# A change to a kernel

A Trainium2 kernel in raw Bass. Each change is traced through the code before it is run; then its result is given, and at the end why.

## The inputs

From the reference program:

~~~python
kernel_name = 'mk_conv_preact_d4_conv_nhwc256_r2_0079f7'
~~~

The reference program's inputs, by name, type and shape:

~~~text
x: float32 [4, 96, 96, 128]
L0_conv_W_qkv: float32 [128, 384]
L0_conv_b_qkv: float32 [384]
L0_conv_W_proj: float32 [128, 128]
L0_conv_b_proj: float32 [128]
L1_conv_w: float32 [3, 3, 4, 128]
L1_conv_b: float32 [128]
L1_conv_gamma: float32 [128]
L1_conv_beta: float32 [128]
L2_conv_w1: float32 [1, 1, 128, 32]
L2_conv_b1: float32 [1, 1, 1, 32]
L2_conv_w2: float32 [3, 3, 128, 32]
L2_conv_b2: float32 [1, 1, 1, 32]
L2_conv_w3: float32 [1, 1, 128, 1]
L2_conv_b3: float32 [1, 1, 1, 1]
L3_conv_w1: float32 [1, 1, 128, 32]
L3_conv_b1: float32 [1, 1, 1, 32]
L3_conv_w2: float32 [3, 3, 128, 32]
L3_conv_b2: float32 [1, 1, 1, 32]
L3_conv_w3: float32 [1, 1, 128, 1]
L3_conv_b3: float32 [1, 1, 1, 1]
~~~

## The kernel

This version passes the check below. Parts that the changes do not touch are left out, as marked.

~~~python
from contextlib import ExitStack
import numpy as np
import concourse.bass as bass
from concourse import mybir
F32 = mybir.dt.float32
F32R = mybir.dt.float32r
ALU = mybir.AluOpType
ACT = mybir.ActivationFunctionType
AX = mybir.AxisListType
P = 128
SIDE = 96
IMG = SIDE * SIDE
BANK = 512
HEADS, HD, WIN = 8, 16, 64
# ... lines 15 to 19 left out
TR = 4
TILE = TR * SIDE
TILES = IMG // TILE
# ... lines 23 to 26 left out
def constants(images):
# ... lines 28 to 31 left out
    rows, own = np.arange(OUT_P), np.arange(2 * P - CB)
    out[:OUT_P, C_SAME:C_SAME + OUT_P] = (rows[:, None] % CB == rows[None] % CB) / np.float32(FIT)
    out[:OUT_P, C_OWN:C_END] = (rows[:, None] % CB == own[None] - (P - CB)) / np.float32(FIT)
# ... lines 35 to 50 left out
def wait(eng, sem, n):
    if not isinstance(n, int) or n > 0:
        eng.wait_ge(sem, n)
# ... lines 54 to 60 left out
class Shared:
    def __init__(self, nc, ctx, images):
# ... lines 63 to 66 left out
        self.stats = self.sb(ctx, "stats", [P, max(images * BLOCKS_C * 24, TILE)])
# ... lines 68 to 71 left out
    def sb(self, ctx, name, shape, dt=F32):
        return ctx.enter_context(self.nc.sbuf_tensor(name, shape, dt))
# ... lines 74 to 82 left out
def split_product(nc, out, w_hi, w_lo, x_hi, x_lo, start=True, stop=True):
    nc.tensor.matmul(out, w_hi, x_hi, start=start, stop=False)
    nc.tensor.matmul(out, w_hi, x_lo, start=False, stop=False)
    return nc.tensor.matmul(out, w_lo, x_hi, start=False, stop=stop)
def as_f32(ap):
    return ap.bitcast(F32)
# ... lines 89 to 91 left out
def load_stage(sh, x_dram, const_dram):
    nc = sh.nc
    rounds = sh.tokens // (LOAD_RING * LOAD_T * P)
    with ExitStack() as ctx:
# ... lines 96 to 98 left out
        turned, kept, counted = sh.sem("load_turned"), sh.sem("load_kept"), sh.sem("load_counted")
# ... lines 100 to 125 left out
        def _(act):
            act.sem_inc(kept, CHUNKS)
            with act.Fori(0, rounds) as g:
                for n in range(CHUNKS):
                    chunk = g * CHUNKS + n
                    act.wait_ge(turned, chunk + 1 + CHUNKS)
                    nc.scalar.activation(sh.x[:, bass.ds(chunk * BANK, BANK)], sh.bank[n][:, :],
                                         ACT.Copy).then_inc(kept, 1)
        @block.vector
        def _(dve):
            with dve.Fori(0, rounds) as g:
                for n in range(CHUNKS):
                    chunk = g * CHUNKS + n
                    dve.wait_ge(kept, chunk + 1 + CHUNKS)
                    nc.vector.bn_stats(sh.stats[:, bass.ds(chunk * 6, 6)],
                                       sh.x[:, bass.ds(chunk * BANK, BANK)]).then_inc(counted, 1)
# ... lines 142 to 149 left out
def group_norm_stage(sh, tag, chunks, centre_only=False):
    nc, B = sh.nc, sh.images
    with ExitStack() as ctx:
# ... lines 153 to 170 left out
        def _(dve):
# ... lines 172 to 177 left out
            link(nc.vector.tensor_tensor(t1[:, :], t3[:, :], sh.gshift[:, 0:B], ALU.subtract))
# ... lines 179 to 205 left out
def attention_stage(sh, w_dram, b_dram, tables_dram, x_rows):
    nc, B = sh.nc, sh.images
    with ExitStack() as ctx:
# ... lines 209 to 225 left out
        top = [sh.sb(ctx, f"at_top{p}", [P, HEADS]) for p in range(2)]
# ... lines 227 to 231 left out
        s = {n: sh.sem(f"at_{n}") for n in (
            "w_in", "w_hi", "w_lo", "bv_done", "b_out", "zeroed", "xn", "xn_hi", "xn_lo", "v", "k",
            "qk", "k_turned", "q_kept", "q_turned",
            "q_r", "k_r", "v_bd", "scores", "limited", "top", "shifted", "exped", "summed", "inv",
            "normed", "turned", "copied", "pv", "o_buf", "projected", "added",
            "counted", "gathered")}
# ... lines 238 to 276 left out
        def _(pool):
# ... lines 278 to 281 left out
            def split_x(q, i):
                pool.wait_ge(s["xn"], q + 1)
                pool.wait_ge(s["xn_hi"], q + 1)
                nc.gpsimd.tensor_tensor(xn_lo[i][:, :], xn[i][:, :], as_f32(xn_hi[i][:, :]),
                                        ALU.subtract).then_inc(s["xn_lo"], 1)
# ... lines 287 to 292 left out
            def rotate_q(q, i):
                pool.wait_ge(s["q_kept"], q + 1)
                for m, at in ((0, T_CQ), (1, T_SQ)):
                    grid = turn[m][:, :].rearrange("p (w n) -> p w n", w=4)
                    last = nc.gpsimd.tensor_tensor(
                        grid, grid, tables[:, at:at + WIN].unsqueeze(1).broadcast_to([P, 4, WIN]), ALU.mult)
# ... lines 299 to 323 left out
        def _(act):
            act.wait_ge(s["w_in"], 48)
            nc.scalar.activation(w_hi[:, :], w[:, 0:4 * P], ACT.Copy).then_inc(s["w_hi"], 1)
# ... lines 327 to 329 left out
            def normalise_x(q, i, image, col):
                wait(act, s["qk"], q - 1)
                wait(act, s["v"], q - 1)
# ... lines 333 to 336 left out
            def keep_v(q, k):
# ... lines 338 to 340 left out
                for half in range(2):
                    rows = slice(WIN * half, WIN * (half + 1))
                    out = v_bd[k][rows, :, :, HD * half:HD * (half + 1)]
                    last = nc.scalar.activation(
                        out, ps_v[rows, :].rearrange("p (w h d) -> p w h d", w=4, d=HD), ACT.Copy)
                last.then_inc(s["v_bd"], 1)
            def keep_q(q):
                act.wait_ge(s["qk"], q + 1)
                wait(act, s["q_r"], q)
# ... lines 350 to 353 left out
            def keep_o(n, half, j):
# ... lines 355 to 358 left out
                for e in range(2):
                    src = ps_o[:, 2 * WIN * e:2 * WIN * (e + 1)].rearrange("p (f i j) -> p i j f", f=2, j=8)
                    last = nc.scalar.activation(o[:, :, e, col:col + inside, :], src[:, :, 0:inside, :],
                                                ACT.Copy)
                    if inside < 8:
                        last = nc.scalar.activation(o[:, :, e, 0:8 - inside, :], src[:, :, inside:8, :],
                                                    ACT.Copy)
# ... lines 366 to 388 left out
            def turn_back(n, p):
                act.wait_ge(s["turned"], n * 2 + p + 5)
                act.wait_ge(s["pv"], n + 1)
                nc.scalar.activation(prob_t[p][:, :, :], ps_t[p][:, :].rearrange("p (h n) -> p h n", h=4),
                                     ACT.Copy).then_inc(s["copied"], 1)
# ... lines 394 to 400 left out
        def _(dve):
            dve.wait_ge(s["w_hi"], 1)
            nc.vector.tensor_tensor(w_lo[:, :], w[:, 0:4 * P], as_f32(w_hi[:, :]),
                                    ALU.subtract).then_inc(s["w_lo"], 1)
# ... lines 405 to 408 left out
            def turn_k(q):
                dve.wait_ge(s["k"], q + 1)
                wait(dve, s["k_r"], q)
# ... lines 412 to 418 left out
            def step(n, j, row):
                i = j % 2
                dve.wait_ge(s["scores"], n + 1)
                for p in range(2):
# ... lines 423 to 431 left out
                    nc.vector.reduce_max(top[p][:, :].rearrange("p (b h) -> p b h", b=2), src, AX.X)\
                        .then_inc(s["top"], 1)
                    dve.wait_ge(s["top"], 2 * n + p + 1)
                    nc.vector.tensor_tensor(
                        out, src, top[p][:, :].rearrange("p (b h) -> p b h", b=2).unsqueeze(3).broadcast_to(split),
                        ALU.subtract).then_inc(s["shifted"], 1)
# ... lines 438 to 445 left out
            def add_projection(row, i):
# ... lines 447 to 449 left out
                xt = sh.x[:, bass.ds(t * TILE, TILE)]
                nc.vector.scalar_tensor_tensor(xt, ps_p[:, 0:TILE], b_out[:, 0:1], xt,
                                               ALU.add, ALU.add).then_inc(s["added"], 1)
                dve.wait_ge(s["added"], p + 2)
                nc.vector.bn_stats(sh.stats[:, bass.ds(t * 6, 6)], xt).then_inc(s["counted"], 1)
# ... lines 455 to 462 left out
        def _(pe):
# ... lines 464 to 470 left out
            def project_in(q, i):
                pe.wait_ge(s["xn_hi"], q + 1)
                pe.wait_ge(s["xn_lo"], q + 1)
                wait(pe, s["k_turned"], q)
                wait(pe, s["q_kept"], q)
                for m in (2, 3, 0, 1):
                    out = (ps_q, ps_k)[m // 2][:, m % 2 * QUAD:(m % 2 + 1) * QUAD]
                    cols = slice(m * P, (m + 1) * P)
                    last = split_product(nc, out, w_hi[:, cols], w_lo[:, cols], xn_hi[i][:, :],
# ... lines 480 to 482 left out
            def project_v(q, i):
                pe.wait_ge(s["xn"], q + 1)
                wait(pe, s["v_bd"], q)
# ... lines 486 to 494 left out
            def score(n, i):
# ... lines 496 to 498 left out
                for wdw in range(4):
                    p = wdw // 2
                    rows = slice(WIN * (wdw % 2), WIN * (wdw % 2 + 1))
                    for half in range(2):
                        heads = slice(P // 2 * half, P // 2 * (half + 1))
                        last = nc.tensor.matmul(
                            ps_s[rows, half, QUAD * p:QUAD * (p + 1)].rearrange("p (h m) -> p h m", m=WIN),
# ... lines 506 to 534 left out
            def project(row, i):
                pe.wait_ge(s["o_buf"], row.number * ROW_STEPS + 1)
                pe.wait_ge(s["added"], row.number * 4 - 3 + i)
                nc.tensor.matmul(ps_p[:, 0:TILE], w_p, o_buf[1 - row.half][:, i * TILE:(i + 1) * TILE],
# ... lines 539 to 556 left out
FIT = 6
SPAN = FIT + 2
CB = 16
BLOCKS_C = P // CB
GROUPS = SIDE // FIT
HALF = GROUPS // 2
ROW_AT = (0, 1, 7, 2, 3, 4, 5, 6)
OUT_P = FIT * CB
# ... lines 565 to 567 left out
def row_copy(sh, x_rows, b, n):
# ... lines 569 to 571 left out
    top = FIT * g0 - 1 + r
    if n >= SPAN:
        g0, g1, top = (0, 1, 0) if r == 0 else (GROUPS - 1, GROUPS, SIDE - 1)
    return (x_rows[b, ROW_AT.index(r), :, g0:g1, :], image[:, top:top + FIT * (g1 - g0 - 1) + 1:FIT, :])
def conv1_stage(sh, w_dram, b_dram, x_rows, y_dram):
# ... lines 577 to 580 left out
    with ExitStack() as ctx:
# ... lines 582 to 593 left out
        s = {n: sh.sem(f"c1_{n}") for n in (
            "w_in", "b_in", "gathered", "w_hi", "w_lo", "chain", "picked", "spread", "tables", "zeroed", "padded", "hi", "lo",
            "conv", "y_kept", "counted")}
# ... lines 597 to 604 left out
        def _(sp):
            sp.dma_start(w, w_dram).then_inc(s["w_in"], 16)
            sp.dma_start(bias[:, :], b_dram).then_inc(s["b_in"], 16)
            def load(u):
# ... lines 609 to 611 left out
                if u >= 2:
                    sp.wait_ge(s["lo"], 2 * (u - 1))
# ... lines 614 to 632 left out
        def _(pool):
            nc.gpsimd.memset(as_f32(ring_hi[:, :, :, :]), 0.0)
            nc.gpsimd.memset(as_f32(ring_lo[:, :, :, :]), 0.0).then_inc(s["zeroed"], 1)
            pool.wait_ge(s["zeroed"], 1)
            pool.wait_ge(s["tables"], 1)
            for u in range(units):
                pool.wait_ge(x_in[u % 2], 16 * (u // 2 + 1))
                for n, (r, g) in enumerate(((0, 0), (SPAN - 1, GROUPS - 1))):
                    part = slice(CB * ROW_AT.index(r), CB * (ROW_AT.index(r) + 1))
                    wait(pool, s["padded"], 2 * u + n)
# ... lines 643 to 645 left out
        def _(act):
            act.wait_ge(s["w_in"], 16)
            for cb in range(BLOCKS_C):
                nc.scalar.activation(w_hi[:, cb], w[:, cb], ACT.Copy).then_inc(s["w_hi"], 1)
# ... lines 650 to 652 left out
            def hi(h):
# ... lines 654 to 659 left out
                wait(act, s["conv"], 2 * (h - C1_RING + 1))
                nc.scalar.activation(ring_hi[:, h % C1_RING, :, 1:1 + SIDE],
                                     raw[:, u % 2, h % 2 * HALF:(h % 2 + 1) * HALF, :], ACT.Identity,
                                     bias=minus[:, column(u)]).then_inc(s["hi"], 1)
            def keep_y(t):
                u, g = t // 4, t % 4 * 4
                act.wait_ge(s["conv"], t + 1)
                if t % 4 == 0:
                    act.wait_ge(s["w_lo"], BLOCKS_C)
                    if u >= 2:
                        act.wait_ge(y_out[u % 2], 16 * (u // 2))
                        act.wait_ge(s["counted"], 4 * (u - 1))
                b, cb = where(u)
                nc.scalar.activation(y[0:OUT_P, u % 2, g:g + 4, :],
                                     sh.bank[t % C1_BANKS][0:OUT_P, 0:TILE].rearrange("p (g c) -> p g c", c=SIDE),
                                     ACT.Identity, scale=scale[0:OUT_P, column(u)],
                                     bias=bias[:, cb:cb + 1]).then_inc(s["y_kept"], 1)
            hi(0)
            hi(1)
            for h in range(halves):
                hi(h + 2)
# ... lines 681 to 683 left out
        def _(dve):
# ... lines 685 to 692 left out
            for cb in range(BLOCKS_C):
                dve.wait_ge(s["w_hi"], cb + 1)
                nc.vector.tensor_tensor(w_lo[:, cb], w[:, cb], as_f32(w_hi[:, cb]), ALU.subtract)\
                    .then_inc(s["w_lo"], 1)
            def lo(h):
# ... lines 698 to 700 left out
                dve.wait_ge(s["hi"], h + 1)
                nc.vector.scalar_tensor_tensor(
                    ring_lo[:, h % C1_RING, :, 1:1 + SIDE], raw[:, u % 2, h % 2 * HALF:(h % 2 + 1) * HALF, :],
                    minus[:, column(u)], as_f32(ring_hi[:, h % C1_RING, :, 1:1 + SIDE]),
                    ALU.add, ALU.subtract).then_inc(s["lo"], 1)
            def count(t):
# ... lines 707 to 710 left out
                nc.vector.bn_stats(sh.stats[0:OUT_P, at * 6:(at + 1) * 6],
                                   y[0:OUT_P, u % 2, g:g + 4, :].rearrange("p g c -> p (g c)"))\
                    .then_inc(s["counted"], 1)
            lo(0)
            lo(1)
            for h in range(halves):
                lo(h + 2)
# ... lines 718 to 720 left out
        def _(pe):
# ... lines 722 to 728 left out
            for t in range(tiles):
# ... lines 730 to 733 left out
                pe.wait_ge(s["hi"], h + 1)
                pe.wait_ge(s["lo"], h + 1)
                wait(pe, s["y_kept"], t - C1_BANKS + 1)
                out = sh.bank[t % C1_BANKS][0:OUT_P, 0:TILE].rearrange("p (g c) -> p g c", c=SIDE)
                for dx in range(3):
                    at = (slice(None), h % C1_RING, slice(t % 2 * 4, t % 2 * 4 + 4), slice(dx, dx + SIDE))
                    last = split_product(nc, out, w_hi[:, cb, dx, :], w_lo[:, cb, dx, :], ring_hi[at], ring_lo[at],
                                         start=dx == 0, stop=dx == 2)
                last.then_inc(s["conv"], 1)
APPLY_G = GROUPS // 2
def batch_norm_stage(sh, gb_dram, y_dram, x_dram):
# ... lines 745 to 747 left out
    rows = APPLY_G * FIT
    per_half = rows // TR
    per_block = B * 4
    with ExitStack() as ctx:
# ... lines 752 to 757 left out
        s = {n: sh.sem(f"bn_{n}") for n in (
            "gb_in", "chain", "averaged", "asked", "rooted", "ready", "relu", "by_pool", "by_dve", "counted",
# ... lines 760 to 768 left out
        def rows_of(n):
            m, i = n // FIT, n % FIT
            return sh.x[:, m * rows * SIDE:(m + 1) * rows * SIDE]\
                .rearrange("p (g i c) -> p g i c", i=FIT, c=SIDE)[:, :, i, :]
        @block.sync
        def _(sp):
# ... lines 775 to 781 left out
            for m in range(halves):
                added(sp, m)
                at = slice(m * rows * SIDE, (m + 1) * rows * SIDE)
# ... lines 785 to 816 left out
        def _(dve):
# ... lines 818 to 823 left out
            link(nc.vector.tensor_tensor(mean[:, :], mean[:, :], both[:, :, 0], ALU.subtract))
# ... lines 825 to 835 left out
            nc.vector.tensor_tensor(shift[:, :], gb[:, 1:2], t1[:, :], ALU.subtract).then_inc(s["ready"], 1)
            for n in range(chunks):
                if not by_pool(n):
                    dve.wait_ge(s["relu"], n + 1)
                    nc.vector.tensor_tensor(rows_of(n), rows_of(n), y[:, n // FIT % 3, n % FIT, :, :], ALU.add)\
                        .then_inc(s["by_dve"], 1)
                if n % FIT == FIT - 1:
                    m = n // FIT
                    added(dve, m)
                    for t in range(m * per_half, (m + 1) * per_half):
                        nc.vector.bn_stats(sh.stats[:, t * 6:(t + 1) * 6],
                                           sh.x[:, t * TILE:(t + 1) * TILE]).then_inc(s["counted"], 1)
W_1, W_1B, W_B1, W_B2, W_3R, W_3C, W_B3, W_E, W_D, W_H, W_END = (
    0, 32, 160, 161, 162, 290, 291, 292, 1156, 2308, 3460)
STRIP_T = 4
STRIP = STRIP_T * TILE
STRIP_ROWS = STRIP_T * TR
IMG_STRIPS = TILES // STRIP_T
BLOCKS = 4
Z_BANKS = 5
X_RING = 9
A_RING = 2
A_F = 8
OLD_RING = (2, 3, 4)
R_RING = (5, 3, 3, 2)
ROWS_RING = 2
TURN_LAG = 22
TILE_LEAD = 5
STENCIL = [(i, dx) for i in (0, 1, 2, 3, -1, 4) for dx in range(3)]
PARTS = (STENCIL[:4], STENCIL[4:11], STENCIL[11:])
def block_rows(i):
    return slice(32 * i, 32 * (i + 1))
def stack_stage(sh, tag, w_dram, x_dram, out_dram=None):
    nc = sh.nc
    strips = sh.images * IMG_STRIPS
    tiles = strips * STRIP_T
    with ExitStack() as ctx:
# ... lines 873 to 879 stand in the diff
        b2, bias1, scale1, shift3 = sb("b2", [P, 1]), *(sb(n, [P, sh.images]) for n in ("bias1", "scale1", "shift3"))
# ... lines 881 to 887 stand in the diff
        relu = [sh.sem(f"{tag}_relu{q}") for q in range(BLOCKS)]
        x_in = [sh.sem(f"{tag}_x_in{i}") for i in range(3)]
        x_out = [sh.sem(f"{tag}_x_out{i}") for i in range(2)]
        old_in = [[sh.sem(f"{tag}_old{q}_in{i}") for i in range(2)] for q in range(3)]
        rows_in = [[sh.sem(f"{tag}_rows{q}_in{i}") for i in range(2)] for q in range(BLOCKS)]
        if out_dram is not None:
            s.update({n: sh.sem(f"{tag}_{n}") for n in ("out_turned", "out_kept")})
        with ExitStack() as prep:
            w = sh.sb(prep, f"{tag}_w", [P, W_END])
            d = sh.sb(prep, f"{tag}_d", [32, 4, P + 1])
            d0, d1, d2, m1 = (sh.sb(prep, f"{tag}_d{i}", [P, P]) for i in range(4))
            m1_f = sh.sb(prep, f"{tag}_m1_f", [P, sh.images, P])
            c1, c3 = sh.sb(prep, f"{tag}_c1", [P, 1]), sh.sb(prep, f"{tag}_c3", [P, 1])
            bias_ps = sh.bank[5][:, 0:sh.images]
            weights = [(hi, lo, w[:, at:at + n].rearrange("p (i t m) -> p i t m", i=3, t=3))
                       for hi, lo, at, n in ((d_hi, d_lo, W_D, 9 * P), (h_hi, h_lo, W_H, 9 * P))]
            weights.append((e_hi, e_lo, w[:, W_E:W_E + 27 * 32].rearrange("p (t m) -> p t m", t=3)))
            block = prep.enter_context(nc.Block())
            @block.sync
            def _(sp):
                sp.dma_start(w[:, :], w_dram).then_inc(s["w_in"], 16)
            @block.tensor
            def _(pe):
                pe.wait_ge(s["w_in"], 16)
                nc.tensor.transpose(sh.bank[0][0:32, 0:P], w[:, W_1:W_1 + 32],
                                    sh.const[:, C_ID:C_ID + P]).then_inc(s["pe_chain"], 1)
                for i in range(3):
                    pe.wait_ge(s["chain"], 2 + 2 * i)
                    nc.tensor.matmul(sh.bank[1 + i][0:32, 0:P + 1], w[0:32, W_1B + 32 * i:W_1B + 32 * (i + 1)],
                                     d[:, i, :], start=True, stop=True).then_inc(s["pe_chain"], 1)
                pe.wait_ge(s["chain"], 8)
                for i in range(4):
                    last = nc.tensor.transpose(sh.bank[4][:, 32 * i:32 * (i + 1)], d[:, i, 0:P],
                                               sh.const[0:32, C_ID:C_ID + 32])
                last.then_inc(s["pe_chain"], 1)
                pe.wait_ge(s["chain"], 13)
                nc.tensor.matmul(bias_ps, m1[:, :], sh.gshift[:, 0:sh.images], start=True,
                                 stop=True).then_inc(s["pe_chain"], 1)
            @block.vector
            def _(dve):
                link = Chain(dve, s["chain"])
                dve.wait_ge(s["w_in"], 16)
                dve.wait_ge(s["pe_chain"], 1)
                link(nc.vector.tensor_copy(d[:, 0, 0:P], sh.bank[0][0:32, 0:P]))
                link(nc.vector.tensor_copy(d[:, 0, P:P + 1], w[0:32, W_B1:W_B1 + 1]))
                for i in range(3):
                    dve.wait_ge(s["pe_chain"], 2 + i)
                    link(nc.vector.tensor_tensor(d[:, i + 1, :], d[:, i, :], sh.bank[1 + i][0:32, 0:P + 1], ALU.add))
                    own = slice(32 * i, 32 * (i + 1))
                    link(nc.vector.tensor_tensor(d[:, i + 1, own], d[:, i + 1, own], d[:, 0, own], ALU.subtract))
                for i in range(4):
                    link(nc.vector.tensor_copy(c1[32 * i:32 * (i + 1), :], d[:, i, P:P + 1]))
                dve.wait_ge(s["pe_chain"], 5)
                link(nc.vector.tensor_copy(m1[:, :], sh.bank[4][:, 0:P]))
                for b in range(sh.images):
                    link(nc.vector.tensor_scalar(m1_f[:, b, :], m1[:, :], sh.gscale[:, b:b + 1], None, ALU.mult))
                link(nc.vector.tensor_copy(m1_hi[:, :, :], m1_f[:, :, :]))
                link(nc.vector.tensor_tensor(m1_lo[:, :, :], m1_f[:, :, :], as_f32(m1_hi[:, :, :]), ALU.subtract))
                dve.wait_ge(s["pe_chain"], 6)
                link(nc.vector.tensor_scalar(bias1[:, :], bias_ps, c1[:, 0:1], None, ALU.add))
                w3 = w[:, W_3R:W_3R + P - 1]
                link(nc.vector.memset(d0[:, 0:1], 1.0))
                link(nc.vector.tensor_scalar(d0[:, 1:P], w3, 1.0, None, ALU.add))
                link(nc.vector.memset(d1[:, 0:1], 0.0))
                link(nc.vector.scalar_tensor_tensor(d1[:, 1:P], w3, -1.0, sh.const[:, C_ID:C_ID + P - 1],
# ... lines 953 to 960 stand in the diff
                link(nc.vector.tensor_tensor(d2[:, :], d2[:, :], sh.const[:, C_ID:C_ID + P], ALU.mult))
                link(nc.vector.reduce_sum(c3[:, :], d2[:, :], AX.X))
                link(nc.vector.tensor_scalar(scale1[:, :], sh.gscale[:, 0:sh.images], 1.0, None, ALU.add))
                link(nc.vector.tensor_scalar(shift3[:, :], sh.gshift[:, 0:sh.images], c3[:, 0:1], None, ALU.add))
                link(nc.vector.tensor_copy(b2[:, :], w[:, W_B2:W_B2 + 1]))
                link(nc.vector.memset(zero[:, :], 0.0))
                dve.wait_ge(s["split"], 1)
                for hi, lo, src in weights:
                    link(nc.vector.tensor_tensor(lo[:], src, as_f32(hi[:]), ALU.subtract))
                for i in (1, 2):
                    link(nc.vector.memset(as_f32(h_lo[block_rows(i), :, :, :]), 0.0))
            @block.scalar
            def _(act):
                act.wait_ge(s["w_in"], 16)
                for hi, lo, src in weights:
                    last = nc.scalar.activation(hi[:], src, ACT.Copy)
                last.then_inc(s["split"], 1)
        x = sb("x", [P, X_RING, STRIP])
        x_hi, x_lo = ([sb(f"x_{n}{i}", [P, TILE], F32R) for i in range(2)] for n in ("hi", "lo"))
        a_f = sb("a_f", [P, A_F // STRIP_T, STRIP_ROWS, SIDE])
        a_hi, a_lo = (sb(f"ring_a_{n}", [P, A_RING, STRIP_ROWS + 2, PITCH], F32R) for n in ("hi", "lo"))
        old = [sb(f"old{q}", [P, OLD_RING[q], TILE]) for q in range(3)]
        delta = sb("delta", [P, 2, TILE])
        z_hi, z_lo = ([sb(f"ring_z{i}_{n}", [P, 2 * STRIP_T, PITCH], F32R) for i in range(3)] for n in ("hi", "lo"))
# ... lines 985 to 991 stand in the diff
        def grid(ap):
            return ap.rearrange("p (g c) -> p g c", c=SIDE)
        def acc(k):
            return ps_z[k % Z_BANKS][:, 0:TILE]
        def first(k):
            return k % IMG_STRIPS == 0
        def final(k):
            return k % IMG_STRIPS == IMG_STRIPS - 1
        def image(k):
            return slice(k // IMG_STRIPS, k // IMG_STRIPS + 1)
        def x_tile(t):
            return x[:, t // STRIP_T % X_RING, t % STRIP_T * TILE:(t % STRIP_T + 1) * TILE]
        def groups(k):
            return STRIP_T * (k % 2), STRIP_T * (k % 2) + STRIP_T
        def neighbours(k):
            lo, hi = groups(k)
            up = [] if first(k) else [((k - 1) % 2, slice(0, STRIP_T - 1), slice(groups(k - 1)[0] + 1, groups(k - 1)[1])),
                                      ((k - 1) % 2, slice(STRIP_T - 1, STRIP_T), slice(lo, lo + 1))]
            if not first(k) and k % 2:
                up = [((k - 1) % 2, slice(0, STRIP_T), slice(1, STRIP_T + 1))]
            if final(k):
                up += [(k % 2, slice(0, STRIP_T - 1), slice(lo + 1, hi)), (k % 2, slice(STRIP_T - 1, STRIP_T), None)]
            if k % 2:
                down = [(1, slice(0, STRIP_T), slice(lo - 1, hi - 1))]
            else:
                before = None if first(k) else slice(2 * STRIP_T - 1, 2 * STRIP_T)
                down = [(0, slice(1, STRIP_T), slice(lo, hi - 1)), (0, slice(0, 1), before)]
            return up, down
        def has(k):
            return 0 <= k < strips
        def has_tile(t):
            return 0 <= t < tiles
        steps = range(-2, strips + 6)
        block = ctx.enter_context(nc.Block())
        @block.sync
        def _(sp):
            def load(k):
                if has(k):
                    if k >= X_RING:
                        sp.wait_ge(x_out[(k - X_RING) % 2], 16 * ((k - X_RING) // 2 + 1))
                    sp.dma_start(x[:, k % X_RING, :], x_dram[:, k * STRIP:(k + 1) * STRIP]).then_inc(x_in[k % 3], 16)
            def turn(k, q):
# ... lines 1034 to 1040 stand in the diff
            def keep_old(k, q):
                if has(k):
                    sp.wait_ge(s["a_hi"], STRIP_T * (k + 1))
                    if k >= OLD_RING[q]:
                        sp.wait_ge(delta_f[q], k - OLD_RING[q] + 1)
                    for i in range(BLOCKS):
                        sp.dma_start(grid(old[q][block_rows(i), k % OLD_RING[q], :]),
                                     a_f[block_rows(q), k % 2, i::TR, :]).then_inc(old_in[q][k % 2], 16)
            def store(k):
                if has(k):
                    if out_dram is None:
                        sp.wait_ge(s["updated"], STRIP_T * (k + 1))
                        sp.dma_start(x_dram[:, k * STRIP:(k + 1) * STRIP], x[:, k % X_RING, :])\
                            .then_inc(x_out[k % 2], 16)
                    else:
                        sp.wait_ge(s["out_kept"], STRIP_T * (k + 1))
                        sp.dma_start(out_dram[k * STRIP:(k + 1) * STRIP, :].rearrange("(q p) c -> p q c", p=P),
                                     x[:, k % X_RING, :].rearrange("p (q c) -> p q c", c=P))\
                            .then_inc(x_out[k % 2], 16)
            load(0)
            load(1)
            for k in steps:
                turn(k - 5, 3)
                if k >= 0:
                    load(k + 2)
                for q in (1, 0, 2):
                    turn(k - 4, q)
                for q in range(3):
                    keep_old(k + 1, q)
                store(k - 6)
            for i in range(2):
                sp.wait_ge(x_out[i], 16 * ((strips + 1 - i) // 2))
        @block.gpsimd
        def _(pool):
            nc.gpsimd.memset(as_f32(a_hi[:]), 0.0)
            nc.gpsimd.memset(as_f32(a_lo[:]), 0.0).then_inc(s["a_zeroed"], 1)
            pool.wait_ge(s["a_zeroed"], 1)
            def low_x(t):
                if has_tile(t):
                    pool.wait_ge(s["x_hi"], t + 1)
                    wait(pool, s["s1"], t - 1)
                    nc.gpsimd.tensor_tensor(x_lo[t % 2][:, :], x_tile(t), as_f32(x_hi[t % 2][:, :]),
                                            ALU.subtract).then_inc(s["x_lo"], 1)
                    pool.wait_ge(s["x_lo"], t + 1)
                    at = image(t // STRIP_T)
                    nc.gpsimd.tensor_scalar(x_tile(t), x_tile(t), scale1[:, at], shift3[:, at], ALU.mult,
                                            ALU.add).then_inc(s["x_scaled"], 1)
            def halo(k, row, src, edge_of_image, signal):
                wait(pool, s["z"], k - 1)
                for ring in (a_hi, a_lo):
                    out = ring[:, k % A_RING, row, :]
                    if edge_of_image:
                        last = nc.gpsimd.memset(as_f32(out), 0.0)
                    else:
                        last = nc.gpsimd.tensor_copy(out, as_f32(ring[:, (k + 1) % A_RING, src, :]))
                last.then_inc(s[signal], 1)
            for k in steps:
                for p in range(STRIP_T):
                    if p == 0 and has(k):
                        if not final(k):
                            pool.wait_ge(s["a_hi"], STRIP_T * (k + 1) + 1)
                            pool.wait_ge(s["a_lo"], STRIP_T * (k + 1) + 1)
                        halo(k, STRIP_ROWS + 1, 1, final(k), "bottom")
                    low_x(STRIP_T * k + p + TILE_LEAD + 1)
                    if p == 3 and has(k + 2):
                        pool.wait_ge(s["a_hi"], STRIP_T * (k + 2))
                        pool.wait_ge(s["a_lo"], STRIP_T * (k + 2))
                        halo(k + 2, 0, STRIP_ROWS, first(k + 2), "top")
        @block.scalar
        def _(act):
            act.wait_ge(s["a_zeroed"], 1)
            act.wait_ge(s["z_zeroed"], 1)
            def high_x(t):
                if has_tile(t):
                    k = t // STRIP_T
                    if t % STRIP_T == 0:
                        act.wait_ge(x_in[k % 3], 16 * (k // 3 + 1))
# ... lines 1118 to 1134 stand in the diff
                k, at = t // STRIP_T, t % STRIP_T * TR
                act.wait_ge(s["s1"], t + 1)
                if t % STRIP_T == 0 and k >= 2:
                    act.wait_ge(s["z"], k - 1)
                    act.wait_ge(s["top"], k)
                    for q in range(3):
                        act.wait_ge(old_in[q][k % 2], 64 * (k // 2))
                wait(act, s["a_lo"], t - A_F + 1)
                bias = bias1[:, image(k)]
                nc.scalar.activation(a_f[:, k % 2, at:at + TR, :], grid(ps_a), ACT.Relu, bias=bias)
                nc.scalar.activation(a_hi[:, k % A_RING, 1 + at:1 + at + TR, inner], grid(ps_a), ACT.Relu,
                                     bias=bias).then_inc(s["a_hi"], 1)
            def keep_r(k, q):
                if has(k):
                    if q < 3:
                        act.wait_ge(delta_f[q], k + 1)
                    else:
                        act.wait_ge(conv[2], k + 1)
                    if k >= R_RING[q]:
                        done = k - R_RING[q]
                        act.wait_ge(rows_in[q][done % 2], 64 * (done // 2 + 1))
                    nc.scalar.activation(r[q][:, k % R_RING[q], :], acc(k), ACT.Relu,
                                         bias=b2[:, 0:1]).then_inc(relu[q], 1)
            def high_delta(k, i, e):
                if not has(k):
                    return
                act.wait_ge(delta_f[i], k + 1)
                wait(act, conv[i], k - 1)
                lo, hi = groups(k)
                nc.scalar.activation(z_hi[i][:, lo:hi, inner], grid(delta[:, e % 2, :]), ACT.Copy)\
                    .then_inc(delta_hi[i], 1)
                act.wait_ge(delta_hi[i], k + 1)
                up, down = neighbours(k)
                for to, rows_, signal in ((up, block_rows(0), next_hi[i]), (down, block_rows(3), prev_hi[i])):
                    for n, (slot, at, src) in enumerate(to):
                        from_ = zero[rows_, :].unsqueeze(1) if src is None else as_f32(z_hi[i][rows_, src, inner])
                        last = nc.scalar.activation(edge[i][rows_, slot, at, inner], from_, ACT.Copy)
                        if at.stop == STRIP_T and to is up or to is down and n == len(to) - 1:
                            last.then_inc(signal, 1)
            for k in steps:
                for p in range(STRIP_T):
                    at = STRIP_T * k + p
                    if p == 1:
                        high_delta(k - 2, 1, 3 * k)
                        keep_r(k - 2, 1)
                    if p == 2:
                        high_delta(k - 3, 2, 3 * k + 1)
                        keep_r(k - 3, 2)
                    if p == 3:
                        high_delta(k, 0, 3 * k + 2)
                        keep_r(k, 0)
# ... lines 1186 to 1192 stand in the diff
                nc.vector.memset(as_f32(z_hi[i][:]), 0.0)
                nc.vector.memset(as_f32(z_lo[i][:]), 0.0)
                last = nc.vector.memset(as_f32(edge[i][:]), 0.0)
            last.then_inc(s["z_zeroed"], 1)
            dve.wait_ge(s["z_zeroed"], 1)
            dve.wait_ge(s["a_zeroed"], 1)
            def low_a(t):
                if has_tile(t):
                    k, at = t // STRIP_T, t % STRIP_T * TR
                    dve.wait_ge(s["a_hi"], t + 1)
# ... lines 1203 to 1214 stand in the diff
                dve.wait_ge(s["f"], u + 1)
                dve.wait_ge(s["x_scaled"], u + 1)
                if out_dram is None:
                    xt = x_tile(u)
                    nc.vector.tensor_tensor(xt, xt, ps_f, ALU.add).then_inc(s["updated"], 1)
                    dve.wait_ge(s["updated"], u + 1)
                    nc.vector.bn_stats(sh.stats[:, u * 6:(u + 1) * 6], xt).then_inc(s["counted"], 1)
                else:
                    wait(dve, s["out_turned"], u)
                    nc.vector.tensor_tensor(result, x_tile(u), ps_f, ALU.add).then_inc(s["updated"], 1)
            def keep_out(u):
                if out_dram is not None and has_tile(u):
                    dve.wait_ge(s["out_turned"], u + 1)
                    nc.vector.tensor_copy(x_tile(u), ps_out).then_inc(s["out_kept"], 1)
            def low_delta(k, i, e):
                if not has(k):
                    return
                if i:
                    dve.wait_ge(conv[i - 1], k + 1)
                else:
                    dve.wait_ge(s["z"], k + 1)
                dve.wait_ge(old_in[i][k % 2], 64 * (k // 2 + 1))
                nc.vector.scalar_tensor_tensor(delta[:, e % 2, :], acc(k), b2[:, 0:1], old[i][:, k % OLD_RING[i], :],
                                               ALU.add, ALU.subtract).then_inc(delta_f[i], 1)
                lo, hi = groups(k)
                dve.wait_ge(delta_hi[i], k + 1)
                dve.wait_ge(delta_f[i], k + 1)
                nc.vector.tensor_tensor(z_lo[i][:, lo:hi, inner], grid(delta[:, e % 2, :]),
                                        as_f32(z_hi[i][:, lo:hi, inner]), ALU.subtract).then_inc(delta_lo[i], 1)
                dve.wait_ge(delta_lo[i], k + 1)
                up, down = neighbours(k)
                for to, of, into, signal in ((up, 0, 1, next_lo[i]), (down, 3, 2, prev_lo[i])):
                    for n, (slot, at, src) in enumerate(to):
                        from_ = zero[block_rows(of), :].unsqueeze(1) if src is None else \
                            as_f32(z_lo[i][block_rows(of), src, inner])
                        last = nc.vector.tensor_copy(edge[i][block_rows(into), slot, at, inner], from_)
                        if at.stop == STRIP_T and to is up or to is down and n == len(to) - 1:
                            last.then_inc(signal, 1)
            for k in steps:
                for p in range(STRIP_T):
                    at = STRIP_T * k + p
                    if p == 1:
                        low_delta(k - 2, 1, 3 * k)
                    if p == 2:
                        low_delta(k - 3, 2, 3 * k + 1)
# ... lines 1260 to 1266 stand in the diff
        def _(pe):
            def dense(k, part):
                if not has(k):
                    return
                if part == 0:
                    pe.wait_ge(s["a_lo"], STRIP_T * (k + 1))
                    pe.wait_ge(s["top"], k + 1)
                    if k >= Z_BANKS:
                        pe.wait_ge(relu[3], k - Z_BANKS + 1)
                if part == 2:
                    pe.wait_ge(s["bottom"], k + 1)
                for i, dx in PARTS[part]:
                    lhs = slice(32 * (4 - i), 32 * (4 - i) + P)
                    at = (slice(None), k % A_RING, slice(1 + i, 1 + i + 3 * TR + 1, TR), slice(dx, dx + SIDE))
                    last = split_product(nc, grid(acc(k)), e_hi[:, dx, lhs], e_lo[:, dx, lhs], a_hi[at], a_lo[at],
                                         start=(i, dx) == STENCIL[0], stop=(i, dx) == STENCIL[-1])
                if part == 2:
                    last.then_inc(s["z"], 1)
            def fold(k, i):
                if not has(k):
                    return
                pe.wait_ge(delta_lo[i], k + 1)
                pe.wait_ge(relu[i], k + 1)
                lo, hi = groups(k)
                out = grid(acc(k))
                for dx in range(3):
                    cols = slice(dx, dx + SIDE)
                    for weight, value in ((d_hi, z_hi), (d_hi, z_lo), (d_lo, z_hi)):
                        nc.tensor.matmul(out, weight[:, i, dx, :], value[i][:, lo:hi, cols], start=False,
                                         stop=False, skip_group_check=True)
                pe.wait_ge(next_hi[i], k + 1)
                pe.wait_ge(next_lo[i], k + 1)
                pe.wait_ge(prev_hi[i], k + 1)
                pe.wait_ge(prev_lo[i], k + 1)
                for dx in range(3):
                    for weight in (h_hi, h_lo):
                        last = nc.tensor.matmul(out, weight[:, i, dx, :], edge[i][:, k % 2, :, dx:dx + SIDE],
                                                start=False, stop=dx == 2 and weight is h_lo, skip_group_check=True)
                last.then_inc(conv[i], 1)
            def mix(at):
                u = at - TURN_LAG - 1
                if out_dram is not None and has_tile(u):
                    pe.wait_ge(s["updated"], u + 1)
                    wait(pe, s["out_kept"], u)
                    for q in range(TILE // P):
                        last = nc.tensor.transpose(ps_out[:, q * P:(q + 1) * P], result[:, q * P:(q + 1) * P],
                                                   sh.const[:, C_ID:C_ID + P])
                    last.then_inc(s["out_turned"], 1)
                t = at + TILE_LEAD
                if has_tile(t):
                    pe.wait_ge(s["x_hi"], t + 1)
                    pe.wait_ge(s["x_lo"], t + 1)
                    wait(pe, s["a_hi"], t)
                    b = t // TILES
                    split_product(nc, ps_a, m1_hi[:, b, :], m1_lo[:, b, :], x_hi[t % 2][:, :],
# ... lines 1322 to 1332 stand in the diff
                mix(at)
                fold(k - 2, 0)
                mix(at + 1)
                dense(k, 1)
                fold(k - 3, 1)
                mix(at + 2)
                dense(k, 2)
                fold(k - 4, 2)
                mix(at + 3)
def program(nc, x, const, at_w, at_b, at_tables, c1_w, c1_b, bn, w2, w3, out):
    images = x.shape[0] // IMG
    with ExitStack() as ctx:
        sh = Shared(nc, ctx, images)
        y = nc.dram_tensor("y", [images, P, FIT, GROUPS, SIDE], F32, kind="Internal").ap()
        x_rows = nc.dram_tensor("x_rows", [images, SPAN, P, GROUPS, SIDE], F32, kind="Internal").ap()
        x_mid = nc.dram_tensor("x_mid", [P, sh.tokens], F32, kind="Internal").ap()
        with ExitStack() as resident:
            sh.x = sh.sb(resident, "x_res", [P, sh.tokens])
            load_stage(sh, x, const)
            group_norm_stage(sh, "gn0", IMG // BANK)
            attention_stage(sh, at_w, at_b, at_tables, x_rows)
            sh.recycle()
            group_norm_stage(sh, "gn1", TILES, centre_only=True)
            conv1_stage(sh, c1_w, c1_b, x_rows, y)
            batch_norm_stage(sh, bn, y, x_mid)
        sh.recycle()
        group_norm_stage(sh, "gn2", TILES)
        stack_stage(sh, "l2", w2, x_mid)
        sh.recycle()
        group_norm_stage(sh, "gn3", TILES)
        stack_stage(sh, "l3", w3, x_mid, out)
def row_taps(w):
    w = np.asarray(w).reshape(3, 3, 4, BLOCKS_C, CB // 4, 4)
    out = np.zeros((SPAN, CB // 4, 4, BLOCKS_C, 3, FIT, CB // 4, 4), np.float32)
    for at, r in enumerate(ROW_AT):
        for i in range(FIT):
            if 0 <= r - i <= 2:
                for group in range(CB // 4):
# ... lines 1371 to 1432 left out
~~~

## The check

Each version is built for the chip and then run in the instruction-level simulator with its race detector on. The run must end, and the outputs must be finite and agree with the reference within bounds. A version can fail by a data race, a semaphore race, a deadlock, NaN or inf, wrong values, a read of memory that it has not written, or a refusal by the build. The simulator fills memory that was never written with NaN and refuses most reads of bytes that still belong to an earlier tile.

## Change 1, to the kernel above

~~~diff
--- before.py
+++ after.py
@@ -873,7 +873,7 @@
         def sb(name, shape, dt=F32):
             return sh.sb(ctx, f"{tag}_{name}", shape, dt)
         m1_hi, m1_lo = sb("m1_hi", [P, sh.images, P], F32R), sb("m1_lo", [P, sh.images, P], F32R)
-        m3_hi, m3_lo = sb("m3_hi", [P, P], F32R), sb("m3_lo", [P, P], F32R)
+        m3 = sb("m3", [P, P])
         e_hi, e_lo = sb("e_hi", [P, 3, 9 * 32], F32R), sb("e_lo", [P, 3, 9 * 32], F32R)
         d_hi, d_lo = sb("d_hi", [P, 3, 3, P], F32R), sb("d_lo", [P, 3, 3, P], F32R)
         h_hi, h_lo = sb("h_hi", [P, 3, 3, P], F32R), sb("h_lo", [P, 3, 3, P], F32R)
@@ -881,7 +881,7 @@
         zero = sb("zero", [P, SIDE])
         s = {n: sh.sem(f"{tag}_{n}") for n in (
             "w_in", "chain", "pe_chain", "split", "z_zeroed", "a_zeroed", "x_hi", "x_lo", "s1", "a_hi", "a_lo",
-            "top", "bottom", "z", "r_hi", "r_lo", "f", "x_scaled", "updated", "counted")}
+            "top", "bottom", "z", "f", "x_scaled", "updated", "counted")}
         conv, delta_f, delta_hi, delta_lo, next_hi, next_lo, prev_hi, prev_lo = (
             [sh.sem(f"{tag}_{n}{i}") for i in range(3)] for n in (
                 "conv", "delta_f", "delta_hi", "delta_lo", "next_hi", "next_lo", "prev_hi", "prev_lo"))
@@ -953,8 +953,7 @@
                                                     ALU.mult, ALU.mult))
                 link(nc.vector.tensor_tensor_scan(d2[:, :], d0[:, :], d1[:, :], w[:, W_3C:W_3C + 1],
                                                   ALU.mult, ALU.add))
-                link(nc.vector.tensor_copy(m3_hi[:, :], d2[:, :]))
-                link(nc.vector.tensor_tensor(m3_lo[:, :], d2[:, :], as_f32(m3_hi[:, :]), ALU.subtract))
+                link(nc.vector.tensor_copy(m3[:, :], d2[:, :]))
                 link(nc.vector.memset(d1[:, :], 0.0))
                 link(nc.vector.tensor_tensor_scan(d2[:, :], d0[:, :], d1[:, :], w[:, W_B3:W_B3 + 1],
                                                   ALU.mult, ALU.add))
@@ -985,7 +984,6 @@
         edge = [sb(f"edge{i}", [P, 2, STRIP_T, PITCH], F32R) for i in range(3)]
         r = [sb(f"r{q}", [P, R_RING[q], TILE]) for q in range(BLOCKS)]
         rows = sb("rows", [P, ROWS_RING, STRIP_ROWS, SIDE])
-        r_hi, r_lo = ([sb(f"r_{n}{i}", [P, TILE], F32R) for i in range(2)] for n in ("hi", "lo"))
         ps_z, ps_a, ps_f, ps_out = sh.bank[0:Z_BANKS], sh.bank[5][:, 0:TILE], sh.bank[6][:, 0:TILE], sh.bank[7][:, 0:TILE]
         result = sh.stats[:, 0:TILE]
         inner = slice(1, 1 + SIDE)
@@ -1034,7 +1032,7 @@
                 if has(k):
                     sp.wait_ge(relu[q], k + 1)
                     if k >= ROWS_RING:
-                        sp.wait_ge(s["r_lo"], STRIP_T * (k - ROWS_RING + 1))
+                        sp.wait_ge(s["f"], STRIP_T * (k - ROWS_RING + 1))
                     for i in range(BLOCKS):
                         sp.dma_start(rows[block_rows(q), k % ROWS_RING, i::TR, :],
                                      grid(r[q][block_rows(i), k % R_RING[q], :])).then_inc(rows_in[q][k % 2], 16)
@@ -1118,17 +1116,6 @@
                     wait(act, s["s1"], t - 1)
                     wait(act, s["x_lo"], t - 1)
                     nc.scalar.activation(x_hi[t % 2][:, :], x_tile(t), ACT.Copy).then_inc(s["x_hi"], 1)
-            def high_r(u):
-                if has_tile(u):
-                    k = u // STRIP_T
-                    if u % STRIP_T == 0:
-                        for q in range(BLOCKS):
-                            act.wait_ge(rows_in[q][k % 2], 64 * (k // 2 + 1))
-                    wait(act, s["f"], u - 1)
-                    wait(act, s["r_lo"], u - 1)
-                    i = u % STRIP_T * TR
-                    nc.scalar.activation(grid(r_hi[u % 2][:, :]), rows[:, k % ROWS_RING, i:i + TR, :],
-                                         ACT.Copy).then_inc(s["r_hi"], 1)
             def keep_a(t):
                 if not has_tile(t):
                     return
@@ -1186,7 +1173,6 @@
                         keep_r(k - 4, 3)
                     keep_a(at + TILE_LEAD)
                     high_x(at + TILE_LEAD + 1)
-                    high_r(at - TURN_LAG + 1)
         @block.vector
         def _(dve):
             for i in range(3):
@@ -1203,12 +1189,6 @@
                     to = (slice(None), k % A_RING, slice(1 + at, 1 + at + TR), inner)
                     nc.vector.tensor_tensor(a_lo[to], a_f[:, k % 2, at:at + TR, :], as_f32(a_hi[:])[to],
                                             ALU.subtract).then_inc(s["a_lo"], 1)
-            def low_r(u):
-                if has_tile(u):
-                    k, i = u // STRIP_T, u % STRIP_T * TR
-                    dve.wait_ge(s["r_hi"], u + 1)
-                    nc.vector.tensor_tensor(grid(r_lo[u % 2][:, :]), rows[:, k % ROWS_RING, i:i + TR, :],
-                                            as_f32(grid(r_hi[u % 2][:, :])), ALU.subtract).then_inc(s["r_lo"], 1)
             def update(u):
                 if not has_tile(u):
                     return
@@ -1260,7 +1240,6 @@
                     if p == 3:
                         low_delta(k, 0, 3 * k + 2)
                     low_a(at + TILE_LEAD)
-                    low_r(at - TURN_LAG + 1)
                     update(at - TURN_LAG)
                     keep_out(at - TURN_LAG - 1)
         @block.tensor
@@ -1322,11 +1301,13 @@
                                   x_lo[t % 2][:, :]).then_inc(s["s1"], 1)
                 u = at - TURN_LAG
                 if has_tile(u):
-                    pe.wait_ge(s["r_hi"], u + 1)
-                    pe.wait_ge(s["r_lo"], u + 1)
+                    k, i = u // STRIP_T, u % STRIP_T * TR
+                    if i == 0:
+                        for q in range(BLOCKS):
+                            pe.wait_ge(rows_in[q][k % 2], 64 * (k // 2 + 1))
                     wait(pe, s["updated"], u)
-                    split_product(nc, ps_f, m3_hi[:, :], m3_lo[:, :], r_hi[u % 2][:, :],
-                                  r_lo[u % 2][:, :]).then_inc(s["f"], 1)
+                    nc.tensor.matmul(grid(ps_f), m3[:, :], rows[:, k % ROWS_RING, i:i + TR, :], start=True,
+                                     stop=True).then_inc(s["f"], 1)
             for k in steps:
                 at = STRIP_T * k
                 dense(k, 0)
~~~

### Trace

1. Hunks in order.
 - Allocation: `m3_hi, m3_lo` (F32R) become `m3` [128,128] in F32.
 - Semaphores `r_hi`, `r_lo` leave the dict `s`.
 - Prep: two linked writes become one copy `d2` to `m3`.
 - Buffers `r_hi`, `r_lo` go (four tiles of 384 words).
 - `turn`: the `rows` slot guard becomes `s["f"]` in place of `s["r_lo"]`.
 - ACT: `high_r` and its call go, with waits on `rows_in`, `f`, `r_lo`.
 - DVE: `low_r` and its call go, with the wait on `r_hi`.
 - PE `mix`: waits on `rows_in` at `i == 0`, then one matmul of `m3` by `rows` into `ps_f`.

2. Names. Are the removed names still used? `s["r_lo"]` stood in `turn`, `high_r`, `low_r` and `mix`, and `s["r_hi"]` in `high_r`, `low_r` and `mix`. All are deleted or replaced, and the rest of the stack stage is shown without them. In `mix`, `k, i = u // STRIP_T, u % STRIP_T * TR` makes both local, and no earlier line of `mix` reads either one. The names resolve.

3. The chain count falls by one. PE waits on `chain` at 2, 4, 6, 8 and 13. Links before the first matmul number 2, each of three rounds adds 2, giving 8; four `c1` copies give 12, and `m1` is 13. The removed link comes after the scan into `d2`, later than all of these, so none of the constants shifts. `m3` is copied from `d2` before the linked second scan overwrites `d2`. The prep block closes before the main block opens, and the first read of `m3` is there.

4. Operand legality. `m3[:, :]` is 128 by 128 F32. `rows[:, k % ROWS_RING, i:i + TR, :]` is [128, 4, 96] F32, with `i` in 0, 4, 8, 12 and `STRIP_ROWS` 16, so the top end is 16. `grid(ps_f)` is [128, 4, 96] in bank 6, 384 words of the 512 that the Trainium skill's PSUM page allows per matmul. Both operands are F32, like `m1` and `sh.gshift` in the prep matmul. `start=True, stop=True` makes a group of one, so the bank's old bits do not matter. The orientation is the one `split_product` used: weight as stationary, rows as moving. The value is the whole product where three partial products stood before, so accuracy does not fall.

5. Is every byte of `rows` written before PE reads it? `turn(k, q)` writes `rows[block_rows(q), k % 2, i::TR, :]` for `i` in 0..3: all 16 rows of partitions 32q..32q+31. Four values of q cover 128 partitions. Each q gives 4 DMAs of 16, so 64 per strip on `rows_in[q][k % 2]`. PE waits for `64 * (k // 2 + 1)`: strip 0 gives 64 on parity 0, strip 1 gives 64 on parity 1, strip 2 gives 128. The DMA page says that only the full count shows landed data; here the wait is the full count. Tiles 1 to 3 of the strip follow on the same PE queue after that wait, so they need no second one.

6. Can strip k+2's increments meet strip k's wait? `turn(k + 2, q)` first waits `s["f"]` at `4 * (k + 1)`. That is the completion of all four matmuls of strip k, the first of which stands behind PE's wait on all four `rows_in`. So strip k has its 64 before strip k+2 issues any. The wait in `keep_r` for `done` is covered too: all increments of `done` come before those of `done + 2`, and nothing clears the semaphore.

7. Is the `rows` slot overwritten while PE reads it? Slot 0 holds strip 0, then strip 2. `turn(2, q)` waits `f >= 4`, attached to the matmuls themselves; matmuls complete in program order by the TensorE page. A middle trip, strip 7, waits `f >= 24`, tiles 0 to 23, strips 0 to 5, and strip 5 owned slot 1. The reader is now PE, and the semaphore is PE's; this closes the WAR.

8. `ps_f` reuse: PE keeps `wait(pe, s["updated"], u)`, and `update(u)` still waits `f >= u + 1` before reading. In `l3` the same counter follows the add into `result`. No overlap on bank 6.

9. Did a removed wait order something else? ACT lost `rows_in`, `f` and `r_lo`. `keep_r` has its own `rows_in` wait for `r[q]`. `high_x` has `x_in`, `s1` and `x_lo`; `keep_a` has `s1`, `z`, `top`, `old_in` and `a_lo`. DVE lost `r_hi`; `update` waits `f` and `x_scaled`, `low_delta` waits `conv` or `z`, `old_in` and `delta_hi`. For `x_in[k % 3]`, `load(k + 3)` at SP step k+1 stands behind `keep_old(k + 1)` of step k, which needs `a_hi` of strip k+1, so load k was consumed. None leaned on the deleted code.

10. Deadlock: `f` comes later than `r_lo` did. At SP step K, `turn(K - 4, q)` waits `f >= 4(K - 5)`, whose last tile is u = 4K-21, run by PE at at = 4K+1: step K, `mix(at + 1)`. What does PE need up to there?
 - `mix(at + 1)` takes t = 4K+6, strip K+1, loaded at SP step K-1. Its `a_hi >= 4K+6` comes from ACT step K p=0.
 - `fold(K - 2, 0)` needs `delta_lo[0]` from DVE step K-2 and `relu[0]` from `keep_r(K - 2, 0)`, with `done` K-7, turned at SP step K-3.
 - `keep_a` of strip K+1 starts at ACT step K-1 p=3 and needs `keep_old(K - 1)`, SP step K-2.
 - `updated >= 4K-21` is DVE step K p=0.
 None waits on SP step K's later lines. `store(K - 6)`, the last call of the same SP step, already waits for `updated` of that same tile in `l2`, and in `l3` for its `out_kept`, so SP could not leave step K before this point in any case.

11. Does PE's new wait close a cycle? Tile u = 4(K-5) runs in `mix(at + 2)` of step K. `rows_in[0..2]` of strip K-5 come from SP step K-1. `rows_in[3]` comes from `turn(K - 5, 3)` at the head of SP step K, which needs `relu[3] >= K - 4` from `keep_r(K - 5, 3)`, ACT step K-1 p=3, behind `fold(K - 5, 2)` in PE step K-1. SP step K-1 ends with `keep_old(K)`, needing `delta_f[1] >= K - 2` from DVE step K-1 after `fold(K - 3, 0)`, also PE step K-1, and `store(K - 7)`, which in `l3` needs `out_turned` from PE step K-1 `mix(at + 2)`. Every producer precedes the wait on PE's own queue.

12. First and last trips. K = 5: strip 0, `turn(0, 3)` needs no `f`. At K = 7, `turn(3, q)` waits `f >= 8`, tile 7 at at = 29, step 7 p=1: consistent with step 10. The last tile, 4·strips-1, has at = 4·strips+21, step strips+5 p=1, the last step of the range. All tiles run.

13. Weighing: no fault found. The riskiest new access is PE reading `rows` directly while SP refills the two slots; `sp.wait_ge(s["f"], STRIP_T * (k - ROWS_RING + 1))` closes it, with the four `rows_in` waits for the other direction. Space only shrinks. The forecast is that it should pass.

Verdict before the run: it passes the check (chance of passing: 94 in 100).

### Result

The version failed with a data race.

~~~text
RaceCondition: Single-core race (core 0)
WRITE(l2_ring_z2_hi) without proper synchronization with prior op READ(l2_ring_z2_hi) which is Activation instruction #2778, but this WRITE is only synchronized with Activation instructions through #2776.
Prior Instruction I-28700 : ACT Activation out=[dt.float32r@l2_edge2_set+75265:[[784, 32], [1, 96]]] in=[dt.float32@l2_ring_z2_hi_set+75951:[[784, 32], [1, 96]], 0, 1, 0] func=ActivationFunctionType.Copy  update:S[l2_prev_hi2]++1
Current Instruction I-28709 : ACT Activation wait:S[l2_conv2]>=22 out=[dt.float32r@l2_ring_z2_hi_set+393:[[784, 128], [98, 4], [1, 96]]] in=[dt.float32@l2_delta_set+384:[[768, 128], [1, 384]], 0, 1, 0] func=ActivationFunctionType.Copy  update:S[l2_delta_hi2]++1
~~~

## Trying a fix

The message sets ACT's read of `z_hi[2]` row 7 (#2778, raising `prev_hi2`), strip 22's last `down` copy, against strip 23's write of rows 4 to 7. That write waits `conv2 >= 22`: `fold(21, 2)` counted `next_hi[2]` 22, which strip 22's last `up` copy raises, two instructions earlier: #2776. Deleting `high_r` set it off: its `r_lo` wait proved ACT's own earlier work finished. `high_x` or another `high_delta` elsewhere does so too, but at strip 23 tiles have run out and the calls between, strips 25 and 24, are empty. The write needs strip 22's `prev_hi[2]`, count 23 = k. Raising the `conv` wait to k would deadlock, since `fold(22, 2)` needs strip 23's `next_hi`. DVE's `z_lo` write already has its own `delta_f` wait.

~~~diff
--- before.py
+++ after.py
@@ -1148,4 +1148,5 @@
                 act.wait_ge(delta_f[i], k + 1)
                 wait(act, conv[i], k - 1)
+                wait(act, prev_hi[i], k)
                 lo, hi = groups(k)
                 nc.scalar.activation(z_hi[i][:, lo:hi, inner], grid(delta[:, e % 2, :]), ACT.Copy)\
~~~

After strip k-1 the count of `prev_hi[i]` is k, raised by the last `down` copy, so the wait covers every edge read before the write. It rests only on earlier ACT instructions and cannot deadlock; the next increment follows it on ACT. All three values of i are covered. What remains is a second fault hidden in the last steps of `l2` or in `l3`; the other tail waits recounted show none. Chance of passing: 90 in 100.

The patched version passed the check.

The run confirms that `wait(act, prev_hi[i], k)` clears the reported race and that no second fault shows in this check; the patched version was not run on a chip. It cures the fault: the write now follows the last edge copy of the strip before. It gives up only the freedom to start the write before that copy completes. The message fixes the last strip: strip 23 exists, and with a strip 24 the wait of `high_delta(24, 1, ...)` for its own `delta_hi[1]` would have ordered the write after #2778.

## Why change 1 failed

The rule comes from the message: issue order on ACT does not count as completion. Before the change, `low_r` waited for an `r_hi` that ACT issued behind the copy, so the return through `r_lo` covered it. The run does not show what a chip would do: the Trainium skill's VectorE page measures stale same-engine reads after writes, while this is a write after a read on ScalarE, a strict FIFO.

The trace in hindsight. Step 9 failed: "None leaned on the deleted code." It listed waits of `keep_r`, `high_x` and `keep_a` but never visited ACT's `high_delta`. It checked that other blocks kept waits of their own, not which completions the removed waits had proved for them. Under the inferred 24 strips, the tail could be run by hand. `high_delta(22, 2, ...)` is in step 25, p = 2, and `high_delta(23, 2, ...)` in step 26, p = 2. `high_x` there would need tiles 108 to 111 of 96. The old `high_r` still had tiles 81 to 84 between the two calls; its wait `r_lo >= 82` at tile 83 proved `r_hi` of tile 81, issued after the edge copy. Step 12 took last trips only for `rows`, and step 13's "no fault found" falls with step 9. The counts in steps 5, 6, 7, 10 and 11 hold on a recount.

To carry over. When a change deletes waits, ask which completions they proved, and check each later buffer reuse on that engine, reuse after the engine's own accesses included, for a completion wait that still covers it, especially in pipeline tail trips where the other blocks return early.
